# A change to a kernel

A Trainium2 kernel in Tile for eight cores. Each change is traced through the code before it is run; then its result is given, and at the end why.

## The inputs

From the reference program:

~~~python
kernel_name = 'mk_sandwich_d1_jaxref_r8_21cedd'
_drawn_inputs = setup_float32
def setup_float32(seed: int=0):
    np.random.seed(seed)
    _w = jnp.asarray
    def _L0_attn_setup():
        import jax, jax.numpy as jnp
        import numpy as np
        B, S, H_DIM = (2, 256, 256)
        N_HEADS, D_HEAD = (16, 128)
        key = jax.random.key(0)
        k1, k2, k3 = jax.random.split(key, 3)
        x = jax.random.normal(k1, (B, S, H_DIM), dtype=jnp.float32)
        w_qkv = jax.random.normal(k2, (H_DIM, 3 * N_HEADS * D_HEAD), dtype=jnp.float32) * 0.02
        w_o = jax.random.normal(k3, (N_HEADS * D_HEAD, H_DIM), dtype=jnp.float32) * 0.02
        return {'x': x, 'w_qkv': w_qkv, 'w_o': w_o}
    _L0_attn_in = _L0_attn_setup()
    def _L0_ffn_setup():
        import jax, jax.numpy as jnp
        import numpy as np
        EPS = 1e-08
        def _bit_quant(w):
            scale = jnp.maximum(jnp.mean(jnp.abs(w)), EPS)
            w_ternary = jnp.clip(jnp.round(w / scale), -1.0, 1.0)
            return w + jax.lax.stop_gradient(w_ternary - w)
        key = jax.random.key(0)
        k = jax.random.split(key, 5)
        emb, dff = (256, 1024)
        B, S = (4, 256)
        x = jax.random.normal(k[0], (B, S, emb), dtype=jnp.float32)
        w1 = jax.random.normal(k[1], (dff, emb), dtype=jnp.float32) * 0.02
        b1 = jax.random.normal(k[2], (dff,), dtype=jnp.float32) * 0.02
        w2 = jax.random.normal(k[3], (emb, dff), dtype=jnp.float32) * 0.02
        b2 = jax.random.normal(k[4], (emb,), dtype=jnp.float32) * 0.02
        return {'x': x, 'w1': w1, 'b1': b1, 'w2': w2, 'b2': b2}
    _L0_ffn_in = _L0_ffn_setup()
    _d = {'L0_attn_x': _L0_attn_in['x'], 'L0_attn_w_qkv': _L0_attn_in['w_qkv'], 'L0_attn_w_o': _L0_attn_in['w_o'], 'L0_ffn_w1': _L0_ffn_in['w1'], 'L0_ffn_b1': _L0_ffn_in['b1'], 'L0_ffn_w2': _L0_ffn_in['w2'], 'L0_ffn_b2': _L0_ffn_in['b2']}
    _x0 = _d['L0_attn_x']
    _d['L0_attn_x'] = jax.random.normal(jax.random.fold_in(jax.random.key(0), 1), (1, 2048, 256), dtype=_x0.dtype)
    del _x0
    return _d
def setup_float32(seed=0):
    import zlib
    import numpy as np
    out = dict(_drawn_inputs(seed))
    spreads = {}
    factors = {'L0_ffn_b1': 64.0, 'L0_ffn_b2': 64.0}
    for name, (base, spread) in spreads.items():
        noise = np.random.default_rng([zlib.crc32(name.encode()), seed]).standard_normal(out[name].shape)
        drawn = base * np.exp(spread * noise) if base else spread * noise
        out[name] = jnp.asarray(drawn.astype(out[name].dtype))
    for name, factor in factors.items():
        out[name] = (out[name] * factor).astype(out[name].dtype)
    return out
def setup_inputs():
    return {k: jnp.asarray(v).astype(jnp.bfloat16) for k, v in setup_float32(0).items()}
~~~

## The kernel

This version passes the check below.

~~~python
import concourse.bass as bass
import concourse.tile as tile
from concourse import mybir
from concourse.masks import make_identity
from concourse.kernels.custom_comms.mesh import (
    tile_mesh_allgather_device,
    tile_mesh_alltoall_device,
)
F32 = mybir.dt.float32
BF16 = mybir.dt.bfloat16
ACTF = mybir.ActivationFunctionType
ALU = mybir.AluOpType
AX = mybir.AxisListType
GROUPS = [list(range(8))]
EPS = 1e-5
MAGIC = 12582912.0
def input_shard_spec():
    return {}
def kernel(tc, ins, outs):
    nc = tc.nc
    x, wqkv, wo = ins["L0_attn_x"], ins["L0_attn_w_qkv"], ins["L0_attn_w_o"]
    w1, b1, w2, b2 = (ins["L0_ffn_" + k] for k in ("w1", "b1", "w2", "b2"))
    x, wqkv, wo, w1, w2 = x[:, :, :], wqkv[:, :], wo[:, :], w1[:, :], w2[:, :]
    b1, b2 = b1[:], b2[:]
    out = outs[0][:, :, :]
    SC = 1.0 / float(128) ** 0.5
    pid = nc.partition_id()
    with (
        tc.sbuf_pool(name="const", bufs=1) as cp,
        tc.sbuf_pool(name="ppool", bufs=6) as pp,
        tc.sbuf_pool(name="work", bufs=4) as wk,
        tc.psum_pool(name="ps", bufs=3) as ps,
        tc.psum_pool(name="psm", bufs=1) as psm,
    ):
        def S(shape, dt, name):
            return cp.tile(shape, dt, name=name)
        xt = S([128, 16, 256], BF16, "xt")
        xv = x.flatten().rearrange("(p t h) -> p t h", p=128, t=16)
        for c in range(4):
            nc.sync.dma_start(out=xt[:, 4 * c:4 * c + 4, :], in_=xv[:, 4 * c:4 * c + 4, :])
        wqk = S([128, 2, 2, 256], BF16, "wqk")
        wv4 = wqkv.rearrange("(kt p) (s f) -> p kt s f", p=128, s=3)
        for s in range(2):
            nc.gpsimd.dma_start(out=wqk[:, :, s, :], in_=wv4[:, :, s, bass.ds(pid * 256, 256)])
        wv = S([128, 2, 2048], BF16, "wv")
        nc.gpsimd.dma_start(out=wv[:], in_=wv4[:, :, 2, :])
        wot = S([128, 16, 256], BF16, "wot")
        nc.gpsimd.dma_start(out=wot[:], in_=wo.rearrange("(h d) n -> d h n", d=128))
        w1t = S([128, 8, 256], BF16, "w1t")
        nc.sync.dma_start(out=w1t[:], in_=w1.rearrange("(t p) d -> p t d", p=128))
        w2t = S([128, 2, 1024], BF16, "w2t")
        nc.sync.dma_start(out=w2t[:], in_=w2.rearrange("(t p) f -> p t f", p=128))
        b1t = S([1, 1024], BF16, "b1t")
        nc.sync.dma_start(out=b1t[:], in_=b1.unsqueeze(0))
        b2t = S([1, 256], BF16, "b2t")
        nc.sync.dma_start(out=b2t[:], in_=b2.unsqueeze(0))
        nc.scalar.preload_act_table_set("natural_log_exp_and_others")
        ident = S([128, 128], BF16, "ident")
        make_identity(nc, ident[:])
        ones_row = S([1, 256], BF16, "ones_row")
        nc.vector.memset(ones_row[:], 1.0)
        ones_mat = S([128, 128], F32, "ones_mat")
        nc.vector.memset(ones_mat[:], 1.0 / (1024 * 256))
        epst = S([128, 1], F32, "epst")
        nc.vector.memset(epst[:], EPS)
        def layernorm_stats(src_list, n, name):
            mv = wk.tile([128, n, 2], F32, name=name + "_mv")
            for i, s in enumerate(src_list):
                st = wk.tile([128, 6], F32, name=name + "_st")
                nc.vector.bn_stats(out=st[:], in_=s)
                nc.vector.bn_aggr(out=mv[:, i, :], in_=st[:])
            ln = wk.tile([128, n], F32, name=name + "_ln")
            nc.scalar.activation(ln[:], mv[:, :, 1], ACTF.Ln, bias=epst[:])
            rs = wk.tile([128, n], F32, name=name + "_rs")
            nc.scalar.activation(rs[:], ln[:], ACTF.Exp, scale=-0.5)
            return mv, rs
        xn = S([128, 16, 256], BF16, "xn")
        xnT = S([128, 2, 2048], BF16, "xnT")
        qT = S([128, 2, 2048], BF16, "qT")
        kT = S([128, 2, 2048], BF16, "kT")
        for c in range(4):
            mv, rs = layernorm_stats([xt[:, 4 * c + i, :] for i in range(4)], 4, "l0")
            for i in range(4):
                t = 4 * c + i
                nc.vector.tensor_scalar(
                    out=xn[:, t, :], in0=xt[:, t, :], scalar1=mv[:, i, 0:1], scalar2=rs[:, i:i + 1],
                    op0=ALU.subtract, op1=ALU.mult)
            for kt in range(2):
                tp = ps.tile([128, 512], BF16, name="tp", tag="s")
                for i in range(4):
                    nc.tensor.transpose(tp[:, 128 * i:128 * i + 128], xn[:, 4 * c + i, 128 * kt:128 * kt + 128], ident[:])
                nc.any.tensor_copy(xnT[:, kt, 512 * c:512 * c + 512], tp[:])
            for h in range(2):
                for s, dst in ((0, qT), (1, kT)):
                    pq = ps.tile([128, 512], F32, name="pq", tag="s")
                    for kt in range(2):
                        nc.tensor.matmul(pq[:], lhsT=wqk[:, kt, s, 128 * h:128 * h + 128],
                                         rhs=xnT[:, kt, 512 * c:512 * c + 512], start=kt == 0, stop=kt == 1)
                    nc.any.tensor_copy(dst[:, h, 512 * c:512 * c + 512], pq[:])
        cacc = psm.tile([128, 32], F32, name="cacc", tag="cacc")
        csend = S([128, 8, 2, 2], F32, "csend")
        first = True
        for h in range(2):
            for q in range(16):
                P = pp.tile([128, 2048], BF16, name="P")
                zp = wk.tile([128, 2], F32, name="zp")
                for half in range(2):
                    sc = ps.tile([128, 1024], F32, name="sc", tag="s")
                    for j in range(2):
                        o = 1024 * half + 512 * j
                        nc.tensor.matmul(sc[:, 512 * j:512 * j + 512], lhsT=qT[:, h, 128 * q:128 * q + 128],
                                         rhs=kT[:, h, o:o + 512], start=True, stop=True)
                    nc.scalar.activation(P[:, 1024 * half:1024 * half + 1024], sc[:], ACTF.Exp, scale=SC,
                                         accum_out=zp[:, half:half + 1])
                z = wk.tile([128, 1], F32, name="z")
                nc.vector.tensor_tensor(z[:], zp[:, 0:1], zp[:, 1:2], ALU.add)
                rz = wk.tile([128, 1], F32, name="rz")
                nc.vector.reciprocal(rz[:], z[:])
                rzb = wk.tile([128, 1], BF16, name="rzb")
                nc.vector.tensor_copy(rzb[:], rz[:])
                for t in range(16):
                    nc.tensor.matmul(cacc[:, 16 * h + t:16 * h + t + 1], lhsT=P[:, 128 * t:128 * t + 128],
                                     rhs=rzb[:], start=first, stop=q == 15, skip_group_check=True)
                    first = False
            nc.vector.tensor_copy(csend[:, :, :, h], cacc[:, 16 * h:16 * h + 16].rearrange("p (r j) -> p r j", j=2))
        xo = S([128, 2, 256], F32, "xo")
        nc.gpsimd.tensor_copy(xo[:], xt[:, bass.ds(pid * 2, 2), :])
        xoT = S([128, 2, 256], BF16, "xoT")
        nc.gpsimd.tensor_copy(xoT[:], xnT[:, :, bass.ds(pid * 256, 256)])
        vT = S([128, 16, 256], BF16, "vT")
        for h in range(0, 16, 2):
            pv = psm.tile([128, 2, 256], F32, name="pv", tag="m")
            for i in range(2):
                for kt in range(2):
                    nc.tensor.matmul(pv[:, i, :], lhsT=wv[:, kt, 128 * (h + i):128 * (h + i) + 128], rhs=xoT[:, kt, :],
                                     start=kt == 0, stop=kt == 1)
            nc.vector.tensor_copy(vT[:, h:h + 2, :], pv[:])
        Y = S([128, 2, 16, 256], BF16, "Y")
        for h in range(16):
            py = psm.tile([128, 2, 256], F32, name="py", tag="m")
            for j in range(2):
                nc.tensor.matmul(py[:, j, :], lhsT=vT[:, h, 128 * j:128 * j + 128], rhs=wot[:, h, :], start=True, stop=True)
            nc.vector.tensor_copy(Y[:, :, h, :], py[:])
        def ternary(w, sview, name):
            asum = S([128, 1], F32, name + "as")
            nc.vector.tensor_reduce(asum[:], w, AX.X, ALU.add, apply_absolute_value=True)
            pt = psm.tile([128, 1], F32, name="pt", tag="m")
            nc.tensor.matmul(pt[:], lhsT=ones_mat[:], rhs=asum[:], start=True, stop=True)
            sc_ = S([128, 1], F32, name + "sc")
            nc.vector.tensor_scalar(out=sc_[:], in0=pt[:], scalar1=1e-8, scalar2=None, op0=ALU.max)
            inv = S([128, 1], F32, name + "inv")
            nc.vector.reciprocal(inv[:], sc_[:])
            nsc = S([128, 1], F32, name + "nsc")
            nc.vector.tensor_scalar(out=nsc[:], in0=sc_[:], scalar1=-1.0, scalar2=None, op0=ALU.mult)
            cl = wk.tile([128, 2048], F32, name="cl", bufs=1)
            nc.gpsimd.tensor_scalar(out=cl[:], in0=w, scalar1=sc_[:], scalar2=nsc[:], op0=ALU.min, op1=ALU.max)
            nc.gpsimd.tensor_scalar(out=cl[:], in0=cl[:], scalar1=inv[:], scalar2=MAGIC, op0=ALU.mult, op1=ALU.add)
            tern = S([128, 2048], BF16, name + "t")
            nc.gpsimd.tensor_scalar(out=tern[:], in0=cl[:], scalar1=-MAGIC, scalar2=1.0, op0=ALU.add, op1=ALU.mult)
            return tern
        w1q = ternary(w1t[:].rearrange("p t d -> p (t d)"), None, "w1")
        w2q = ternary(w2t[:].rearrange("p t f -> p (t f)"), None, "w2")
        w1T = S([128, 2, 8, 128], BF16, "w1T")
        for kt in range(2):
            for g in range(2):
                tp = psm.tile([128, 4, 128], BF16, name="tpw", tag="m")
                for i in range(4):
                    ft = 4 * g + i
                    nc.tensor.transpose(tp[:, i, :], w1q[:, ft * 256 + kt * 128:ft * 256 + kt * 128 + 128], ident[:])
                nc.vector.tensor_copy(w1T[:, kt, 4 * g:4 * g + 4, :], tp[:])
        w2T = S([128, 8, 256], BF16, "w2T")
        for g in range(4):
            tp = psm.tile([128, 2, 2, 128], BF16, name="tpw2", tag="m")
            for i in range(2):
                for dt in range(2):
                    ft = 2 * g + i
                    nc.tensor.transpose(tp[:, i, dt, :], w2q[:, dt * 1024 + ft * 128:dt * 1024 + ft * 128 + 128], ident[:])
            nc.vector.tensor_copy(w2T[:, 2 * g:2 * g + 2, :].rearrange("p i (dt d) -> p i dt d", dt=2), tp[:])
        crecv = S([128, 8, 4], F32, "crecv")
        tile_mesh_alltoall_device(tc, crecv[:], csend[:].rearrange("p r j h -> p r (j h)"), replica_groups=GROUPS)
        x1 = S([128, 2, 256], F32, "x1")
        x2 = S([128, 2, 256], BF16, "x2")
        x2T = S([128, 2, 256], BF16, "x2T")
        po = psm.tile([128, 2, 256], F32, name="po", tag="m")
        for j in range(2):
            for h in range(16):
                dg = wk.tile([128, 128], BF16, name="dg", bufs=8)
                nc.vector.tensor_scalar(out=dg[:], in0=ident[:], scalar1=crecv[:, h // 2, 2 * j + h % 2:2 * j + h % 2 + 1],
                                        scalar2=None, op0=ALU.mult)
                nc.tensor.matmul(po[:, j, :], lhsT=dg[:], rhs=Y[:, j, h, :], start=(h == 0 and j == 0), stop=h == 15,
                                 skip_group_check=True)
        mv, rs = layernorm_stats([po[:, j, :] for j in range(2)], 2, "l1")
        for j in range(2):
            t = wk.tile([128, 256], F32, name="lt")
            nc.vector.tensor_scalar(out=t[:], in0=po[:, j, :], scalar1=mv[:, j, 0:1], scalar2=rs[:, j:j + 1],
                                    op0=ALU.subtract, op1=ALU.mult)
            nc.vector.tensor_tensor(x1[:, j, :], t[:], xo[:, j, :], ALU.add)
        mv, rs = layernorm_stats([x1[:, j, :] for j in range(2)], 2, "l2")
        for j in range(2):
            nc.vector.tensor_scalar(out=x2[:, j, :], in0=x1[:, j, :], scalar1=mv[:, j, 0:1], scalar2=rs[:, j:j + 1],
                                    op0=ALU.subtract, op1=ALU.mult)
        tp = ps.tile([128, 2, 256], BF16, name="tp2", tag="s")
        for kt in range(2):
            for j in range(2):
                nc.tensor.transpose(tp[:, kt, 128 * j:128 * j + 128], x2[:, j, 128 * kt:128 * kt + 128], ident[:])
        nc.vector.tensor_copy(x2T[:], tp[:])
        gT = S([128, 8, 256], BF16, "gT")
        for g in range(2):
            ph = ps.tile([128, 4, 256], F32, name="ph", tag="s")
            for i in range(4):
                ft = 4 * g + i
                nc.tensor.matmul(ph[:, i, :], lhsT=b1t[:, 128 * ft:128 * ft + 128], rhs=ones_row[:], start=i % 2 == 0, stop=False,
                                 skip_group_check=True)
            for i in range(4):
                ft = 4 * g + i
                for kt in range(2):
                    nc.tensor.matmul(ph[:, i, :], lhsT=w1T[:, kt, ft, :], rhs=x2T[:, kt, :], start=False, stop=kt == 1,
                                     skip_group_check=True)
            nc.scalar.activation(gT[:, 4 * g:4 * g + 4, :], ph[:], ACTF.Gelu)
        pf = psm.tile([128, 2, 256], F32, name="pf", tag="m")
        for j in range(2):
            nc.tensor.matmul(pf[:, j, :], lhsT=ones_row[:, 0:128], rhs=b2t[:], start=j == 0, stop=False, skip_group_check=True)
            for ft in range(8):
                nc.tensor.matmul(pf[:, j, :], lhsT=gT[:, ft, 128 * j:128 * j + 128], rhs=w2T[:, ft, :], start=False, stop=ft == 7,
                                 skip_group_check=True)
        mv, rs = layernorm_stats([pf[:, j, :] for j in range(2)], 2, "l3")
        res = S([128, 512], BF16, "res")
        for j in range(2):
            t = wk.tile([128, 256], F32, name="lt")
            nc.vector.tensor_scalar(out=t[:], in0=pf[:, j, :], scalar1=mv[:, j, 0:1], scalar2=rs[:, j:j + 1],
                                    op0=ALU.subtract, op1=ALU.mult)
            nc.vector.tensor_tensor(res[:, 256 * j:256 * j + 256], t[:], x1[:, j, :], ALU.add)
        every = S([128, 8, 512], BF16, "every")
        tile_mesh_allgather_device(tc, every[:], res[:], "R p f -> S p R f", replica_groups=GROUPS)
        nc.sync.dma_start(out=out.flatten().rearrange("(p f) -> p f", p=128), in_=every[:].rearrange("p r f -> p (r f)"))
~~~

## The check

Each version is built for the chip and then run in the instruction-level simulator with its race detector on. The run must end, and the outputs must be finite and agree with the reference within bounds. A version can fail by a data race, a semaphore race, a deadlock, NaN or inf, wrong values, a read of memory that it has not written, or a refusal by the build. The simulator fills memory that was never written with NaN and refuses most reads of bytes that still belong to an earlier tile. Tile gives a tile its slot at its first write; tiles of one tag take their slots in the order in which the code first writes them, while other ready work may be reordered; a deadlock over slots is found when the kernel is built.

## Change 1, to the kernel above

~~~diff
--- before.py
+++ after.py
@@ -8,14 +8,17 @@
 )
 F32 = mybir.dt.float32
 BF16 = mybir.dt.bfloat16
+I32 = mybir.dt.int32
 ACTF = mybir.ActivationFunctionType
 ALU = mybir.AluOpType
 AX = mybir.AxisListType
+ET = mybir.EngineType
 GROUPS = [list(range(8))]
 EPS = 1e-5
 MAGIC = 12582912.0
+SC = 1.0 / float(128) ** 0.5
 def input_shard_spec():
-    return {}
+    return {"L0_attn_x": (None, ("core_a", "core_b", "hbm"), None)}
 def kernel(tc, ins, outs):
     nc = tc.nc
     x, wqkv, wo = ins["L0_attn_x"], ins["L0_attn_w_qkv"], ins["L0_attn_w_o"]
@@ -23,213 +26,322 @@
     x, wqkv, wo, w1, w2 = x[:, :, :], wqkv[:, :], wo[:, :], w1[:, :], w2[:, :]
     b1, b2 = b1[:], b2[:]
     out = outs[0][:, :, :]
-    SC = 1.0 / float(128) ** 0.5
-    pid = nc.partition_id()
+    V, A, PE, G = nc.vector, nc.scalar, nc.tensor, nc.gpsimd
     with (
         tc.sbuf_pool(name="const", bufs=1) as cp,
-        tc.sbuf_pool(name="ppool", bufs=6) as pp,
+        tc.sbuf_pool(name="ppool", bufs=7) as pp,
         tc.sbuf_pool(name="work", bufs=4) as wk,
         tc.psum_pool(name="ps", bufs=3) as ps,
         tc.psum_pool(name="psm", bufs=1) as psm,
+        tc.manual_schedule(engines={ET.PE, ET.Activation, ET.DVE, ET.Pool, ET.SP}),
     ):
         def S(shape, dt, name):
             return cp.tile(shape, dt, name=name)
-        xt = S([128, 16, 256], BF16, "xt")
-        xv = x.flatten().rearrange("(p t h) -> p t h", p=128, t=16)
-        for c in range(4):
-            nc.sync.dma_start(out=xt[:, 4 * c:4 * c + 4, :], in_=xv[:, 4 * c:4 * c + 4, :])
+        pid = nc.sync.partition_id()
+        xs = S([128, 2, 256], BF16, "xs")
+        xv = x.flatten().rearrange("(p t h) -> p t h", p=128, t=2)
+        nc.sync.dma_start(out=xs[:, 0, :], in_=xv[:, 0, :])
+        nc.scalar.dma_start(out=xs[:, 1, :], in_=xv[:, 1, :])
+        A.preload_act_table_set("natural_log_exp_and_others")
         wqk = S([128, 2, 2, 256], BF16, "wqk")
         wv4 = wqkv.rearrange("(kt p) (s f) -> p kt s f", p=128, s=3)
         for s in range(2):
-            nc.gpsimd.dma_start(out=wqk[:, :, s, :], in_=wv4[:, :, s, bass.ds(pid * 256, 256)])
-        wv = S([128, 2, 2048], BF16, "wv")
-        nc.gpsimd.dma_start(out=wv[:], in_=wv4[:, :, 2, :])
+            nc.sync.dma_start(out=wqk[:, :, s, :], in_=wv4[:, :, s, bass.ds(pid * 256, 256)])
+        wv = [S([128, 2, 1024], BF16, f"wv{i}") for i in range(2)]
+        nc.sync.dma_start(out=wv[0][:], in_=wv4[:, :, 2, 0:1024])
         wot = S([128, 16, 256], BF16, "wot")
-        nc.gpsimd.dma_start(out=wot[:], in_=wo.rearrange("(h d) n -> d h n", d=128))
         w1t = S([128, 8, 256], BF16, "w1t")
-        nc.sync.dma_start(out=w1t[:], in_=w1.rearrange("(t p) d -> p t d", p=128))
         w2t = S([128, 2, 1024], BF16, "w2t")
-        nc.sync.dma_start(out=w2t[:], in_=w2.rearrange("(t p) f -> p t f", p=128))
         b1t = S([1, 1024], BF16, "b1t")
-        nc.sync.dma_start(out=b1t[:], in_=b1.unsqueeze(0))
         b2t = S([1, 256], BF16, "b2t")
-        nc.sync.dma_start(out=b2t[:], in_=b2.unsqueeze(0))
-        nc.scalar.preload_act_table_set("natural_log_exp_and_others")
         ident = S([128, 128], BF16, "ident")
         make_identity(nc, ident[:])
+        epst = S([128, 1], F32, "epst")
+        V.memset(epst[:], EPS)
         ones_row = S([1, 256], BF16, "ones_row")
-        nc.vector.memset(ones_row[:], 1.0)
+        V.memset(ones_row[:], 1.0)
         ones_mat = S([128, 128], F32, "ones_mat")
-        nc.vector.memset(ones_mat[:], 1.0 / (1024 * 256))
-        epst = S([128, 1], F32, "epst")
-        nc.vector.memset(epst[:], EPS)
-        def layernorm_stats(src_list, n, name):
-            mv = wk.tile([128, n, 2], F32, name=name + "_mv")
-            for i, s in enumerate(src_list):
-                st = wk.tile([128, 6], F32, name=name + "_st")
-                nc.vector.bn_stats(out=st[:], in_=s)
-                nc.vector.bn_aggr(out=mv[:, i, :], in_=st[:])
-            ln = wk.tile([128, n], F32, name=name + "_ln")
-            nc.scalar.activation(ln[:], mv[:, :, 1], ACTF.Ln, bias=epst[:])
-            rs = wk.tile([128, n], F32, name=name + "_rs")
-            nc.scalar.activation(rs[:], ln[:], ACTF.Exp, scale=-0.5)
-            return mv, rs
-        xn = S([128, 16, 256], BF16, "xn")
-        xnT = S([128, 2, 2048], BF16, "xnT")
+        V.memset(ones_mat[:], 1.0 / (1024 * 256))
+        def rstd(var, name):
+            ln = wk.tile([128, 1], F32, name=name + "_ln")
+            A.activation(ln[:], var, ACTF.Ln, bias=epst[:])
+            rs = wk.tile([128, 1], F32, name=name + "_rs")
+            A.activation(rs[:], ln[:], ACTF.Exp, scale=-0.5)
+            return rs
+        def stats(src, name):
+            st = wk.tile([128, 6], F32, name=name + "_st")
+            V.bn_stats(out=st[:], in_=src)
+            mv = wk.tile([128, 2], F32, name=name + "_mv")
+            V.bn_aggr(out=mv[:], in_=st[:])
+            return mv
+        xoT = S([128, 2, 2, 128], BF16, "xoT")
+        xg = [S([128, 8, 2, 128], BF16, f"xg{j}") for j in range(2)]
+        xn = S([128, 2, 256], BF16, "xn")
+        mvs = [stats(xs[:, j, :], "l0") for j in range(2)]
+        rss = [rstd(mvs[j][:, 1:2], "l0") for j in range(2)]
+        mine = [S([128, 2, 128], BF16, f"mine{j}") for j in range(2)]
+        for j in range(2):
+            V.tensor_scalar(out=xn[:, j, :], in0=xs[:, j, :], scalar1=mvs[j][:, 0:1], scalar2=rss[j][:],
+                            op0=ALU.subtract, op1=ALU.mult)
+            tp = ps.tile([128, 2, 128], BF16, name="tp", tag="s")
+            for kt in range(2):
+                PE.transpose(tp[:, kt, :], xn[:, j, 128 * kt:128 * kt + 128], ident[:])
+            V.tensor_copy(mine[j][:], tp[:])
+            A.copy(xoT[:, :, j, :], tp[:])
+            tile_mesh_allgather_device(tc, xg[j][:].rearrange("p r k f -> p r (k f)"),
+                                       mine[j][:].rearrange("p k f -> p (k f)"),
+                                       "R p f -> S p R f", replica_groups=GROUPS)
         qT = S([128, 2, 2048], BF16, "qT")
         kT = S([128, 2, 2048], BF16, "kT")
-        for c in range(4):
-            mv, rs = layernorm_stats([xt[:, 4 * c + i, :] for i in range(4)], 4, "l0")
-            for i in range(4):
-                t = 4 * c + i
-                nc.vector.tensor_scalar(
-                    out=xn[:, t, :], in0=xt[:, t, :], scalar1=mv[:, i, 0:1], scalar2=rs[:, i:i + 1],
-                    op0=ALU.subtract, op1=ALU.mult)
+        def proj(s, h, c, eng, tag):
+            dst = (qT, kT)[s]
+            pool = ps if tag == "s" else psm
+            pq = pool.tile([128, 512], F32, name="pq", tag=tag)
             for kt in range(2):
-                tp = ps.tile([128, 512], BF16, name="tp", tag="s")
-                for i in range(4):
-                    nc.tensor.transpose(tp[:, 128 * i:128 * i + 128], xn[:, 4 * c + i, 128 * kt:128 * kt + 128], ident[:])
-                nc.any.tensor_copy(xnT[:, kt, 512 * c:512 * c + 512], tp[:])
-            for h in range(2):
-                for s, dst in ((0, qT), (1, kT)):
-                    pq = ps.tile([128, 512], F32, name="pq", tag="s")
-                    for kt in range(2):
-                        nc.tensor.matmul(pq[:], lhsT=wqk[:, kt, s, 128 * h:128 * h + 128],
-                                         rhs=xnT[:, kt, 512 * c:512 * c + 512], start=kt == 0, stop=kt == 1)
-                    nc.any.tensor_copy(dst[:, h, 512 * c:512 * c + 512], pq[:])
-        cacc = psm.tile([128, 32], F32, name="cacc", tag="cacc")
-        csend = S([128, 8, 2, 2], F32, "csend")
-        first = True
-        for h in range(2):
-            for q in range(16):
-                P = pp.tile([128, 2048], BF16, name="P")
-                zp = wk.tile([128, 2], F32, name="zp")
-                for half in range(2):
-                    sc = ps.tile([128, 1024], F32, name="sc", tag="s")
-                    for j in range(2):
-                        o = 1024 * half + 512 * j
-                        nc.tensor.matmul(sc[:, 512 * j:512 * j + 512], lhsT=qT[:, h, 128 * q:128 * q + 128],
-                                         rhs=kT[:, h, o:o + 512], start=True, stop=True)
-                    nc.scalar.activation(P[:, 1024 * half:1024 * half + 1024], sc[:], ACTF.Exp, scale=SC,
-                                         accum_out=zp[:, half:half + 1])
-                z = wk.tile([128, 1], F32, name="z")
-                nc.vector.tensor_tensor(z[:], zp[:, 0:1], zp[:, 1:2], ALU.add)
-                rz = wk.tile([128, 1], F32, name="rz")
-                nc.vector.reciprocal(rz[:], z[:])
-                rzb = wk.tile([128, 1], BF16, name="rzb")
-                nc.vector.tensor_copy(rzb[:], rz[:])
-                for t in range(16):
-                    nc.tensor.matmul(cacc[:, 16 * h + t:16 * h + t + 1], lhsT=P[:, 128 * t:128 * t + 128],
-                                     rhs=rzb[:], start=first, stop=q == 15, skip_group_check=True)
-                    first = False
-            nc.vector.tensor_copy(csend[:, :, :, h], cacc[:, 16 * h:16 * h + 16].rearrange("p (r j) -> p r j", j=2))
-        xo = S([128, 2, 256], F32, "xo")
-        nc.gpsimd.tensor_copy(xo[:], xt[:, bass.ds(pid * 2, 2), :])
-        xoT = S([128, 2, 256], BF16, "xoT")
-        nc.gpsimd.tensor_copy(xoT[:], xnT[:, :, bass.ds(pid * 256, 256)])
+                PE.matmul(pq[:], lhsT=wqk[:, kt, s, 128 * h:128 * h + 128],
+                          rhs=xg[c // 2][:, 4 * (c % 2):4 * (c % 2) + 4, kt, :], start=kt == 0, stop=kt == 1)
+            d = dst[:, h, 512 * c:512 * c + 512]
+            return lambda: (A.copy(d, pq[:]) if eng == "A" else V.tensor_copy(d, pq[:]))
         vT = S([128, 16, 256], BF16, "vT")
-        for h in range(0, 16, 2):
-            pv = psm.tile([128, 2, 256], F32, name="pv", tag="m")
+        def vwork(h, eng, tag):
+            pool = ps if tag == "s" else psm
+            pv = pool.tile([128, 2, 256], F32, name="pv", tag=tag)
             for i in range(2):
+                w = wv[(h + i) // 8]
+                o = 128 * ((h + i) % 8)
                 for kt in range(2):
-                    nc.tensor.matmul(pv[:, i, :], lhsT=wv[:, kt, 128 * (h + i):128 * (h + i) + 128], rhs=xoT[:, kt, :],
-                                     start=kt == 0, stop=kt == 1)
-            nc.vector.tensor_copy(vT[:, h:h + 2, :], pv[:])
-        Y = S([128, 2, 16, 256], BF16, "Y")
-        for h in range(16):
+                    PE.matmul(pv[:, i, :], lhsT=w[:, kt, o:o + 128], rhs=xoT[:, kt, :, :],
+                              start=kt == 0, stop=kt == 1)
+            d = vT[:, h:h + 2, :]
+            return lambda: (A.copy(d, pv[:]) if eng == "A" else V.tensor_copy(d, pv[:]))
+        Y = S([128, 16, 2, 256], BF16, "Y")
+        def ywork(h):
             py = psm.tile([128, 2, 256], F32, name="py", tag="m")
             for j in range(2):
-                nc.tensor.matmul(py[:, j, :], lhsT=vT[:, h, 128 * j:128 * j + 128], rhs=wot[:, h, :], start=True, stop=True)
-            nc.vector.tensor_copy(Y[:, :, h, :], py[:])
-        def ternary(w, sview, name):
+                PE.matmul(py[:, j, :], lhsT=vT[:, h, 128 * j:128 * j + 128], rhs=wot[:, h, :], start=True, stop=True)
+            return lambda: V.tensor_copy(Y[:, h, :, :], py[:])
+        w1T = S([128, 2, 8, 128], BF16, "w1T")
+        w2T = S([128, 8, 256], BF16, "w2T")
+        w1q = S([128, 2048], BF16, "w1q")
+        w2q = S([128, 2048], BF16, "w2q")
+        def tern_scale(w, name):
             asum = S([128, 1], F32, name + "as")
-            nc.vector.tensor_reduce(asum[:], w, AX.X, ALU.add, apply_absolute_value=True)
+            V.tensor_reduce(asum[:], w, AX.X, ALU.add, apply_absolute_value=True)
             pt = psm.tile([128, 1], F32, name="pt", tag="m")
-            nc.tensor.matmul(pt[:], lhsT=ones_mat[:], rhs=asum[:], start=True, stop=True)
+            PE.matmul(pt[:], lhsT=ones_mat[:], rhs=asum[:], start=True, stop=True)
             sc_ = S([128, 1], F32, name + "sc")
-            nc.vector.tensor_scalar(out=sc_[:], in0=pt[:], scalar1=1e-8, scalar2=None, op0=ALU.max)
             inv = S([128, 1], F32, name + "inv")
-            nc.vector.reciprocal(inv[:], sc_[:])
             nsc = S([128, 1], F32, name + "nsc")
-            nc.vector.tensor_scalar(out=nsc[:], in0=sc_[:], scalar1=-1.0, scalar2=None, op0=ALU.mult)
+            def fin():
+                V.tensor_scalar(out=sc_[:], in0=pt[:], scalar1=1e-8, scalar2=None, op0=ALU.max)
+                V.reciprocal(inv[:], sc_[:])
+                V.tensor_scalar(out=nsc[:], in0=sc_[:], scalar1=-1.0, scalar2=None, op0=ALU.mult)
+            return fin, sc_, inv, nsc
+        def tern_quant(w, dst, sc_, inv, nsc):
             cl = wk.tile([128, 2048], F32, name="cl", bufs=1)
-            nc.gpsimd.tensor_scalar(out=cl[:], in0=w, scalar1=sc_[:], scalar2=nsc[:], op0=ALU.min, op1=ALU.max)
-            nc.gpsimd.tensor_scalar(out=cl[:], in0=cl[:], scalar1=inv[:], scalar2=MAGIC, op0=ALU.mult, op1=ALU.add)
-            tern = S([128, 2048], BF16, name + "t")
-            nc.gpsimd.tensor_scalar(out=tern[:], in0=cl[:], scalar1=-MAGIC, scalar2=1.0, op0=ALU.add, op1=ALU.mult)
-            return tern
-        w1q = ternary(w1t[:].rearrange("p t d -> p (t d)"), None, "w1")
-        w2q = ternary(w2t[:].rearrange("p t f -> p (t f)"), None, "w2")
-        w1T = S([128, 2, 8, 128], BF16, "w1T")
-        for kt in range(2):
-            for g in range(2):
-                tp = psm.tile([128, 4, 128], BF16, name="tpw", tag="m")
-                for i in range(4):
+            G.tensor_scalar(out=cl[:], in0=w, scalar1=sc_[:], scalar2=nsc[:], op0=ALU.min, op1=ALU.max)
+            G.tensor_scalar(out=cl[:], in0=cl[:], scalar1=inv[:], scalar2=MAGIC, op0=ALU.mult, op1=ALU.add)
+            G.tensor_scalar(out=dst[:], in0=cl[:], scalar1=-MAGIC, scalar2=1.0, op0=ALU.add, op1=ALU.mult)
+        def w1tr(kt):
+            tp = psm.tile([128, 8, 128], BF16, name="tpw", tag="m")
+            for ft in range(8):
+                PE.transpose(tp[:, ft, :], w1q[:, ft * 256 + kt * 128:ft * 256 + kt * 128 + 128], ident[:])
+            return lambda: V.tensor_copy(w1T[:, kt, :, :], tp[:])
+        def w2tr(g):
+            tp = psm.tile([128, 4, 2, 128], BF16, name="tpw2", tag="m")
+            for i in range(4):
+                for dt in range(2):
                     ft = 4 * g + i
-                    nc.tensor.transpose(tp[:, i, :], w1q[:, ft * 256 + kt * 128:ft * 256 + kt * 128 + 128], ident[:])
-                nc.vector.tensor_copy(w1T[:, kt, 4 * g:4 * g + 4, :], tp[:])
-        w2T = S([128, 8, 256], BF16, "w2T")
-        for g in range(4):
-            tp = psm.tile([128, 2, 2, 128], BF16, name="tpw2", tag="m")
-            for i in range(2):
-                for dt in range(2):
-                    ft = 2 * g + i
-                    nc.tensor.transpose(tp[:, i, dt, :], w2q[:, dt * 1024 + ft * 128:dt * 1024 + ft * 128 + 128], ident[:])
-            nc.vector.tensor_copy(w2T[:, 2 * g:2 * g + 2, :].rearrange("p i (dt d) -> p i dt d", dt=2), tp[:])
-        crecv = S([128, 8, 4], F32, "crecv")
-        tile_mesh_alltoall_device(tc, crecv[:], csend[:].rearrange("p r j h -> p r (j h)"), replica_groups=GROUPS)
+                    PE.transpose(tp[:, i, dt, :], w2q[:, dt * 1024 + ft * 128:dt * 1024 + ft * 128 + 128], ident[:])
+            return lambda: V.tensor_copy(w2T[:, 4 * g:4 * g + 4, :].rearrange("p i (dt d) -> p i dt d", dt=2), tp[:])
+        for h in range(0, 8, 2):
+            vwork(h, "A" if h % 4 else "V", "s")()
+        proj(1, 0, 0, "V", "s")()
+        proj(0, 0, 0, "A", "s")()
+        proj(1, 0, 1, "V", "s")()
+        G.tensor_copy(wv[1][0:1, 0, 0:1], xg[1][0:1, 0, 0, 0:1])
+        nc.sync.dma_start(out=wv[1][:], in_=wv4[:, :, 2, 1024:2048])
+        nc.sync.dma_start(out=wot[:], in_=wo.rearrange("(h d) n -> d h n", d=128))
+        nc.sync.dma_start(out=w1t[:], in_=w1.rearrange("(t p) d -> p t d", p=128))
+        nc.sync.dma_start(out=w2t[:], in_=w2.rearrange("(t p) f -> p t f", p=128))
+        nc.sync.dma_start(out=b1t[:], in_=b1.unsqueeze(0))
+        nc.sync.dma_start(out=b2t[:], in_=b2.unsqueeze(0))
+        cacc = psm.tile([128, 32], F32, name="cacc", tag="cacc")
+        csend = [S([128, 8, 2], F32, f"csend{h}") for h in range(2)]
+        crecv = [S([128, 8, 2], F32, f"crecv{h}") for h in range(2)]
+        sc_t, P_t, rz_t, zp_t = {}, {}, {}, {}
+        state = {"first": True}
+        def scores(s):
+            i, half = divmod(s, 2)
+            h, q = divmod(i, 16)
+            sc = ps.tile([128, 1024], F32, name="sc", tag="s")
+            for jj in range(2):
+                o = 1024 * half + 512 * jj
+                PE.matmul(sc[:, 512 * jj:512 * jj + 512], lhsT=qT[:, h, 128 * q:128 * q + 128],
+                          rhs=kT[:, h, o:o + 512], start=True, stop=True)
+            sc_t[s] = sc
+        def on_act(i):
+            return i < 2 or i % 16 >= 14 or i % 3 == 2
+        def expo(s):
+            i, half = divmod(s, 2)
+            if half == 0:
+                P_t[i] = pp.tile([128, 2048], BF16, name="P")
+                if on_act(i):
+                    zp_t[i] = wk.tile([128, 2], F32, name="zp", bufs=6)
+            kw = dict(accum_out=zp_t[i][:, half:half + 1]) if on_act(i) else {}
+            A.activation(P_t[i][:, 1024 * half:1024 * half + 1024], sc_t.pop(s)[:], ACTF.Exp, scale=SC, **kw)
+        def zwork(i):
+            z = wk.tile([128, 1], F32, name="z")
+            if on_act(i):
+                V.tensor_tensor(z[:], zp_t[i][:, 0:1], zp_t[i][:, 1:2], ALU.add)
+            else:
+                zs = wk.tile([128, 2048], BF16, name="zs", bufs=1)
+                V.tensor_scalar(out=zs[:], in0=P_t[i][:], scalar1=1.0, scalar2=0.0, op0=ALU.mult, op1=ALU.add,
+                                accum_out=z[:])
+            rzb = wk.tile([128, 1], BF16, name="rzb", bufs=6)
+            with nc.allow_low_precision("bf16 matmul operand"):
+                V.reciprocal(rzb[:], z[:])
+            rz_t[i] = rzb
+        def colsum(i):
+            h, q = divmod(i, 16)
+            P, rzb = P_t.pop(i), rz_t.pop(i)
+            for t in range(16):
+                PE.matmul(cacc[:, 16 * h + t:16 * h + t + 1], lhsT=P[:, 128 * t:128 * t + 128],
+                          rhs=rzb[:], start=state["first"], stop=q == 15, skip_group_check=True)
+                state["first"] = False
+        def send(h):
+            V.tensor_copy(csend[h][:].rearrange("p r j -> p j r"), cacc[:, 16 * h:16 * h + 16].rearrange("p (j r) -> p j r", j=2))
+            tile_mesh_alltoall_device(tc, crecv[h][:], csend[h][:], replica_groups=GROUPS)
+        hold = {}
+        def ts1():
+            fin, *hold["w1"] = tern_scale(w1t[:].rearrange("p t d -> p (t d)"), "w1")
+            return fin
+        def ts2():
+            tern_quant(w1t[:].rearrange("p t d -> p (t d)"), w1q, *hold["w1"])
+            fin, *hold["w2"] = tern_scale(w2t[:].rearrange("p t f -> p (t f)"), "w2")
+            return fin
+        def tq2():
+            tern_quant(w2t[:].rearrange("p t f -> p (t f)"), w2q, *hold["w2"])
+            return lambda: None
+        fill = []
+        fill += [(4, lambda c=c: proj(0, 0, c, "V", "m")) for c in (1,)]
+        fill += [(4, lambda h=h: vwork(h, "V", "m")) for h in (8, 10, 12, 14)]
+        fill += [(4, lambda c=c: proj(0, 0, c, "V", "m")) for c in (2,)]
+        fill += [(4, lambda h=h: ywork(h)) for h in range(0, 3)]
+        fill += [(4, lambda c=c: proj(0, 0, c, "V", "m")) for c in (3,)]
+        fill += [(4, ts1), (4, ts2), (4, tq2)]
+        for c in range(4):
+            fill += [(4, lambda c=c: proj(1, 1, c, "V", "m"))]
+        fill += [(4, lambda: proj(0, 1, 0, "V", "m"))]
+        fill += [(4, lambda h=h: ywork(h)) for h in range(3, 10)]
+        fill += [(4, lambda c=c: proj(0, 1, c, "V", "m")) for c in (1, 2, 3)]
+        fill += [(4, lambda kt=kt: w1tr(kt)) for kt in range(2)]
+        fill += [(4, lambda g=g: w2tr(g)) for g in range(2)]
+        fill += [(4, lambda h=h: ywork(h)) for h in range(10, 16)]
+        po_h = {}
+        def diagA(j):
+            if j == 0:
+                po_h["po"] = psm.tile([128, 2, 256], F32, name="po", tag="m")
+            po = po_h["po"]
+            for hh in range(8):
+                dg = wk.tile([128, 128], BF16, name="dg", bufs=8)
+                V.tensor_scalar(out=dg[:], in0=ident[:], scalar1=crecv[0][:, hh, j:j + 1], scalar2=None, op0=ALU.mult)
+                PE.matmul(po[:, j, :], lhsT=dg[:], rhs=Y[:, 2 * hh, j, :], start=(hh == 0 and j == 0), stop=False,
+                          skip_group_check=True)
+            return lambda: None
+        fill += [(56, lambda: diagA(0)), (58, lambda: diagA(1))]
+        LAG = 3
+        scores(0)
+        proj(1, 0, 2, "V", "s")()
+        proj(1, 0, 3, "A", "s")()
+        scores(1)
+        pend = None
+        for s in range(64):
+            i, half = divmod(s, 2)
+            if s + 2 < 64:
+                scores(s + 2)
+            expo(s)
+            if half == 0 and i >= LAG:
+                colsum(i - LAG)
+                if i - LAG == 15:
+                    send(0)
+            if pend is not None:
+                pend()
+                pend = None
+            if half == 0 and i >= 1:
+                zwork(i - 1)
+            if fill and s >= fill[0][0]:
+                if half == 1 or on_act(i - 1) or len(fill) > (64 - s) * 0.72:
+                    pend = fill.pop(0)[1]()
+        if pend is not None:
+            pend()
+        for f in fill:
+            f[1]()()
+        zwork(31)
+        for i in range(32 - LAG, 32):
+            colsum(i)
+        send(1)
+        po = po_h["po"]
         x1 = S([128, 2, 256], F32, "x1")
         x2 = S([128, 2, 256], BF16, "x2")
-        x2T = S([128, 2, 256], BF16, "x2T")
-        po = psm.tile([128, 2, 256], F32, name="po", tag="m")
-        for j in range(2):
-            for h in range(16):
+        ph = [ps.tile([128, 8, 128], F32, name=f"ph{j}", tag="s") for j in range(2)]
+        for j in range(2):
+            for ft in range(8):
+                PE.matmul(ph[j][:, ft, :], lhsT=b1t[:, 128 * ft:128 * ft + 128], rhs=ones_row[:, 0:128],
+                          start=ft % 4 == 0, stop=False, skip_group_check=True)
+        for j in range(2):
+            for hh in range(8):
                 dg = wk.tile([128, 128], BF16, name="dg", bufs=8)
-                nc.vector.tensor_scalar(out=dg[:], in0=ident[:], scalar1=crecv[:, h // 2, 2 * j + h % 2:2 * j + h % 2 + 1],
-                                        scalar2=None, op0=ALU.mult)
-                nc.tensor.matmul(po[:, j, :], lhsT=dg[:], rhs=Y[:, j, h, :], start=(h == 0 and j == 0), stop=h == 15,
-                                 skip_group_check=True)
-        mv, rs = layernorm_stats([po[:, j, :] for j in range(2)], 2, "l1")
-        for j in range(2):
+                c = crecv[1][:, hh, j:j + 1]
+                if j == 0 or hh < 3:
+                    V.tensor_scalar(out=dg[:], in0=ident[:], scalar1=c, scalar2=None, op0=ALU.mult)
+                else:
+                    A.activation(dg[:], ident[:], ACTF.Copy, scale=c)
+                PE.matmul(po[:, j, :], lhsT=dg[:], rhs=Y[:, 2 * hh + 1, j, :], start=False, stop=hh == 7,
+                          skip_group_check=True)
+        nmr = [None, None]
+        for j in range(2):
+            mv = stats(po[:, j, :], "l1")
+            rs = rstd(mv[:, 1:2], "l1")
+            V.scalar_tensor_tensor(out=x1[:, j, :], in0=po[:, j, :], scalar=rs[:], in1=xs[:, j, :], op0=ALU.mult, op1=ALU.add)
+            nmr[j] = wk.tile([128, 1], F32, name="nmr")
+            V.tensor_tensor(nmr[j][:], mv[:, 0:1], rs[:], ALU.mult)
+        x2T = [S([128, 2, 128], BF16, f"x2T{j}") for j in range(2)]
+        for j in range(2):
+            mv = stats(x1[:, j, :], "l2")
+            rs = rstd(mv[:, 1:2], "l2")
+            V.tensor_scalar(out=x2[:, j, :], in0=x1[:, j, :], scalar1=mv[:, 0:1], scalar2=rs[:],
+                            op0=ALU.subtract, op1=ALU.mult)
+            tp = psm.tile([128, 2, 128], BF16, name="tp2", tag="m")
+            for kt in range(2):
+                PE.transpose(tp[:, kt, :], x2[:, j, 128 * kt:128 * kt + 128], ident[:])
+            V.tensor_copy(x2T[j][:], tp[:])
+            G.tensor_scalar(out=x1[:, j, :], in0=x1[:, j, :], scalar1=nmr[j][:], scalar2=None, op0=ALU.subtract)
+        A.preload_act_table_set("gelu_and_others")
+        gT = [S([128, 8, 128], BF16, f"gT{j}") for j in range(2)]
+        for j in range(2):
+            for ft in range(8):
+                for kt in range(2):
+                    PE.matmul(ph[j][:, ft, :], lhsT=w1T[:, kt, ft, :], rhs=x2T[j][:, kt, :], start=False, stop=kt == 1,
+                              skip_group_check=True)
+            A.activation(gT[j][:], ph[j][:], ACTF.Gelu)
+        A.preload_act_table_set("natural_log_exp_and_others")
+        res = [S([128, 256], BF16, f"res{j}") for j in range(2)]
+        every = [S([128, 8, 256], BF16, f"every{j}") for j in range(2)]
+        ov = out.flatten().rearrange("(r p t h) -> t p r h", r=8, p=128, t=2)
+        pf = psm.tile([128, 2, 256], F32, name="pf", tag="cacc")
+        for j in range(2):
+            PE.matmul(pf[:, j, :], lhsT=ones_row[:, 0:128], rhs=b2t[:], start=j == 0, stop=False, skip_group_check=True)
+        for j in range(2):
+            for ft in range(8):
+                PE.matmul(pf[:, j, :], lhsT=gT[j][:, ft, :], rhs=w2T[:, ft, :], start=False, stop=ft == 7,
+                          skip_group_check=True)
+        for j in range(2):
+            mv = stats(pf[:, j, :], "l3")
+            rs = rstd(mv[:, 1:2], "l3")
             t = wk.tile([128, 256], F32, name="lt")
-            nc.vector.tensor_scalar(out=t[:], in0=po[:, j, :], scalar1=mv[:, j, 0:1], scalar2=rs[:, j:j + 1],
-                                    op0=ALU.subtract, op1=ALU.mult)
-            nc.vector.tensor_tensor(x1[:, j, :], t[:], xo[:, j, :], ALU.add)
-        mv, rs = layernorm_stats([x1[:, j, :] for j in range(2)], 2, "l2")
-        for j in range(2):
-            nc.vector.tensor_scalar(out=x2[:, j, :], in0=x1[:, j, :], scalar1=mv[:, j, 0:1], scalar2=rs[:, j:j + 1],
-                                    op0=ALU.subtract, op1=ALU.mult)
-        tp = ps.tile([128, 2, 256], BF16, name="tp2", tag="s")
-        for kt in range(2):
-            for j in range(2):
-                nc.tensor.transpose(tp[:, kt, 128 * j:128 * j + 128], x2[:, j, 128 * kt:128 * kt + 128], ident[:])
-        nc.vector.tensor_copy(x2T[:], tp[:])
-        gT = S([128, 8, 256], BF16, "gT")
-        for g in range(2):
-            ph = ps.tile([128, 4, 256], F32, name="ph", tag="s")
-            for i in range(4):
-                ft = 4 * g + i
-                nc.tensor.matmul(ph[:, i, :], lhsT=b1t[:, 128 * ft:128 * ft + 128], rhs=ones_row[:], start=i % 2 == 0, stop=False,
-                                 skip_group_check=True)
-            for i in range(4):
-                ft = 4 * g + i
-                for kt in range(2):
-                    nc.tensor.matmul(ph[:, i, :], lhsT=w1T[:, kt, ft, :], rhs=x2T[:, kt, :], start=False, stop=kt == 1,
-                                     skip_group_check=True)
-            nc.scalar.activation(gT[:, 4 * g:4 * g + 4, :], ph[:], ACTF.Gelu)
-        pf = psm.tile([128, 2, 256], F32, name="pf", tag="m")
-        for j in range(2):
-            nc.tensor.matmul(pf[:, j, :], lhsT=ones_row[:, 0:128], rhs=b2t[:], start=j == 0, stop=False, skip_group_check=True)
-            for ft in range(8):
-                nc.tensor.matmul(pf[:, j, :], lhsT=gT[:, ft, 128 * j:128 * j + 128], rhs=w2T[:, ft, :], start=False, stop=ft == 7,
-                                 skip_group_check=True)
-        mv, rs = layernorm_stats([pf[:, j, :] for j in range(2)], 2, "l3")
-        res = S([128, 512], BF16, "res")
-        for j in range(2):
-            t = wk.tile([128, 256], F32, name="lt")
-            nc.vector.tensor_scalar(out=t[:], in0=pf[:, j, :], scalar1=mv[:, j, 0:1], scalar2=rs[:, j:j + 1],
-                                    op0=ALU.subtract, op1=ALU.mult)
-            nc.vector.tensor_tensor(res[:, 256 * j:256 * j + 256], t[:], x1[:, j, :], ALU.add)
-        every = S([128, 8, 512], BF16, "every")
-        tile_mesh_allgather_device(tc, every[:], res[:], "R p f -> S p R f", replica_groups=GROUPS)
-        nc.sync.dma_start(out=out.flatten().rearrange("(p f) -> p f", p=128), in_=every[:].rearrange("p r f -> p (r f)"))
+            V.tensor_scalar(out=t[:], in0=pf[:, j, :], scalar1=mv[:, 0:1], scalar2=rs[:],
+                            op0=ALU.subtract, op1=ALU.mult)
+            V.tensor_tensor(res[j][:], t[:], x1[:, j, :], ALU.add)
+            tile_mesh_allgather_device(tc, every[j][:], res[j][:], "R p f -> S p R f", replica_groups=GROUPS)
+            nc.sync.dma_start(out=ov[j], in_=every[j][:])
~~~

### Trace

1. The hunks in order.
 - Header: `I32`, `ET` and a module-level `SC`; `input_shard_spec` shards `L0_attn_x` on its token axis.
 - Pools: `ppool` goes from 6 to 7 bufs, and `tc.manual_schedule(...)` lists all five engines.
 - Loads: `xs` is the local 256 tokens, `wv` is split in two, and most weight loads move to later on SP.
 - Front: local layernorm, transposes, and two allgathers into `xg[0]`, `xg[1]`.
 - Helpers: `proj`, `vwork`, `ywork`, `w1tr`, `w2tr` issue PE work and return a closure that does the PSUM copy.
 - Main loop: 64 half-steps with `scores(s + 2)`, `expo(s)`, a lagged `colsum`, `pend`, `zwork` and one item of `fill`.
 - Tail: two all-to-alls, `po` split into even and odd heads, `ph` per token block, `pf` on tag "cacc", and two output allgathers.

2. Token layout. `xv` gives row 2p+t on each core, and `ov` uses "(r p t h) -> t p r h", the same row within shard r. `proj` for chunk c reads `xg[c // 2]`, ranks 4*(c%2) to +3, so column block t is j = t//8, r = t%8. `send` splits `cacc` as "(j r)", which is the same mapping. Core hh owns heads 2hh and 2hh+1 through `pid * 256`, and `po` uses `Y[:, 2 * hh, j, :]` with `crecv[0]` and `2 * hh + 1` with `crecv[1]`. These agree.

3. PSUM. Tag "s" takes 3 slots of 4 KiB, which is six banks; "cacc" and "m" take one bank each, giving eight. `tpw` and `tpw2` are 8*128*2 = 2048 bytes, one bank. `ph[j]` has `start=ft % 4 == 0`, one start per 2 KiB bank (4*128*4 bytes). The Trainium skill's PSUM page says that a start clears the written bits of the whole bank in the written quadrants, so later columns in that bank overwrite and then add. `po` starts only at hh = 0, j = 0, and `cacc` only once. Closed.

4. Does the "m" slot lock up? A fill item writes it and `pend()` reads it in the next trip, ahead of the next pop. `po` takes the slot at `diagA(0)`; the remaining `m` user in `fill` is only `diagA(1)`, which reuses `po`. `tp2` is written after both `scalar_tensor_tensor` reads of `po`. No cycle there.

5. `P` has 7 slots and at most about five live tiles with `LAG = 3`; `zp` and `rzb` have 6. `sc` has 3 slots with at most s, s+1 and s+2 live. These close too.

6. Who writes `qT` before the reads in `scores`? Before the loop the code writes only `qT` h=0 chunk 0, and all four `kT` h=0 chunks (c = 0, 1, then 2 and 3 around `scores(0)`). Every other chunk comes from `fill`. Within trip s the order is `scores(s + 2)`, then `expo`, then `pend()`, then the pop. A chunk popped at trip a is therefore copied at trip a+1 after `scores(a + 3)`, and the first score that may use it is `scores(a + 4)`.

7. Indices of `fill`: 0 is q chunk 1; 1-4 `vwork`; 5 q chunk 2; 6-8 `ywork`; 9 q chunk 3; 10-12 `ts1`, `ts2`, `tq2`; 13-16 `proj(1, 1, c)`; 17 `proj(0, 1, 0)`; 18-24 `ywork`; 25-27 `proj(0, 1, 1..3)`; 28-31 transposes; 32-37 `ywork`; 38-39 `diagA`. Total 40.

8. Pops happen on every odd s from 5, and on even s only if `on_act(i - 1)` or `len(fill) > (64 - s) * 0.72`. Trips:
 - s=4: i-1=1 is on ACT, item 0. s=5: 1. s=6: i-1=2, item 2. s=7: 3.
 - s=8: i-1=3, not on ACT, and 36 > 40.3 is false; none. s=9: 4. s=10: none (35 against 38.9). s=11: 5.
 - s=12: i-1=5, item 6. s=13: 7. s=14: none. s=15: 8. s=16: none. s=17: 9.
 - s=18: i-1=8, item 10. s=19: 11. s=20: none (28 against 31.7). s=21: 12. s=22: none. s=23: 13.
 - s=24: i-1=11, item 14. s=25: 15. s=26: none (24 against 27.4). s=27: 16. s=28: i-1=13, and 13%3=1, 13%16=13, 23 > 25.9 false; none. s=29: 17.

9. Needs for head 0: chunk 1 is first read by `scores(8)`, popped at 4, limit 4: met exactly. Chunk 2 by `scores(16)`: limit 12, popped at 11. Chunk 3 by `scores(24)`: limit 20, popped at 17. All three are met.

10. Needs for head 1: `scores(32)` has i=16, h=1, q=0 and reads `qT[:, 1, 0:128]` and `kT[:, 1, 0:1024]`. The `kT` items 13 and 14 are popped at 23 and 24, and 15 and 16 at 25 and 27, so all of `kT` is ready. `qT` h=1 chunk 0 is item 17, limit 28, popped at 29. Its copy runs in trip 30 by `pend()`, which follows `scores(s + 2)` = `scores(32)` in that same trip.

11. Can a dependency rescue that order? The copy into `qT[:, 1, 0:512]` is issued after the read, so what Tile tracks is a write after read, and `scores(32)` goes first. `S` takes `qT` from the bufs=1 pool, and no earlier line writes h=1. The matmul reads bytes nobody has written.

12. Is this one boundary slip? Continue: s=30 item 18 (i-1=14), 31: 19, 32: 20 (i-1=15), 33: 21, 34: none, 35: 22, 36: 23 (i-1=17), 37: 24, 38: none (15 against 18.7), 39: 25. Item 25 is q chunk 1 of head 1, first read by `scores(40)` in trip 38; the copy is in trip 40, after `scores(42)`. A second unwritten read, by a wider margin.

13. Remaining places. `hold["w1"]` is finished by `pend()` before `ts2` runs. `x1` minus `nmr` comes after the l2 statistics, which a per-row constant does not change. `wv[1]` is touched by GpSimd before its DMA, an ordered write. No build refusal shows in the printed operands.

14. Ranking: the read of `qT[:, 1, 0:128]` in `scores(32)` follows from Python's trace order, so it is met on every schedule, with `scores(40)` to `scores(42)` behind it. The bytes are NaN-filled in the simulator, so a NaN report is the alternative name for the same fault; its root is a read of memory that was never written. The forecast is a failure of that kind.

Verdict before the run: it reads memory that it has not written, or goes out of bounds (chance of passing: 4 in 100).

### Result

The version read memory that it had not written, or went out of bounds.

~~~text
concourse.bass_interp.WorkerFailure: Worker process crashed during simulation: 1 (exit code 1), 2 (exit code 1), 3 (exit code 1), 4 (exit code 1), 5 (exit code 1), 6 (exit code 1), 7 (exit code 1), 8 (exit code 1)
Worker 1 raised RuntimeError: Attempt to read data for sbuf tensor qT_186 (id: 33) accessed memory that's uninitialized
(The other workers' errors are in this exception's `raised`, and on stderr.)
~~~

## Trying a fix

Steps 10 and 12 found this fault. The uninitialized `qT_186` is `qT`: item 17, popped at 29, is copied after `scores(32)`; item 25, popped at 39, after `scores(40)` to `scores(42)`. Both `proj` items must precede their limits, 28 and 36. Reordering `fill` keeps its length and pop trips.

~~~diff
--- before.py
+++ after.py
@@ -231,9 +231,10 @@
         fill += [(4, lambda c=c: proj(0, 0, c, "V", "m")) for c in (3,)]
         fill += [(4, ts1), (4, ts2), (4, tq2)]
+        fill += [(4, lambda: proj(0, 1, 0, "V", "m"))]
         for c in range(4):
             fill += [(4, lambda c=c: proj(1, 1, c, "V", "m"))]
-        fill += [(4, lambda: proj(0, 1, 0, "V", "m"))]
+        fill += [(4, lambda: proj(0, 1, 1, "V", "m"))]
         fill += [(4, lambda h=h: ywork(h)) for h in range(3, 10)]
-        fill += [(4, lambda c=c: proj(0, 1, c, "V", "m")) for c in (1, 2, 3)]
+        fill += [(4, lambda c=c: proj(0, 1, c, "V", "m")) for c in (2, 3)]
         fill += [(4, lambda kt=kt: w1tr(kt)) for kt in range(2)]
         fill += [(4, lambda g=g: w2tr(g)) for g in range(2)]
~~~

Head 1's `qT` chunks 0 and 1 are now popped at 23 and 30, before their limits 28 and 36. The `kT` chunks move to 24, 25, 27 and 29. The last meets its limit exactly: its copy is in trip 30, and `scores(33)` is in trip 31. Chunks 2 and 3 stay at 41 and 42, within 44 and 52. No tile is added. The main risk is a later fault in the collectives or the tail that the crash hid. Chance of passing: 82 in 100.

The patched version passed the check.

The run confirms that the reordered `fill` ends with values within bounds; the patched version was not run on a chip. It cures the fault, because the copies are now traced before the reads. The collectives and the tail passed too. All projections of head 1 stay in `fill`. `kT` chunk 3 of head 1, like `qT` chunk 1 of head 0, has no slack, so a later pop would bring the fault back.

## Why change 1 failed

Tile draws dependencies in the order of the code: a write traced after a read gives that read nothing to wait for. The change set this off by moving projections into `fill`, behind a prefetch of two scores and a deferred copy. The original kernel issued all projections into `qT` and `kT` before any score. A chip would multiply leftover SBUF bytes into the scores, so its output could be wrong (not run).

The trace in hindsight. Steps 8, 10 and 12 decided it, and a recount of the pops, indices and limits gives the same numbers. Two side remarks are wrong. Step 1 places both all-to-alls in the tail, but `send(0)` is called inside the loop, at trip 36. Step 13 says that a per-row constant leaves the l2 statistics unchanged, but it shifts the mean; only the variance and `x2`, from which that mean is subtracted, stay the same. The result settles that the read of `qT` is refused as unwritten rather than reported first as NaN, the alternative left open in step 14. The failing run did not report the second read, step 12, separately: it is in `qT` too, and the run stopped at the first unwritten read. The patched version moves both copies ahead of their reads, so its pass does not test either move alone.

To carry over. When the writes of a tile are moved into a work queue drained inside a software-pipelined loop, count for each item the trip of its pop and of its deferred copy, and compare that with the trip that traces its first read, prefetch distance included.
